# A change to a kernel

A Trainium2 kernel in raw Bass. Each change is traced through the code before it is run; then its result is given, and at the end why.

## The inputs

From the reference program:

~~~python
kernel_name = 'mk_conv_seq_d2_conv_nchw512_d00502'
_drawn_inputs = setup_inputs
def setup_inputs(seed: int = 0):
    np.random.seed(seed)
    _w = jnp.asarray
    def _rec_inputs():
        import jax
        import jax.numpy as jnp
        _gk = jax.random.key(seed)
        x = -9.26e-05 + 0.9999 * jax.random.normal(jax.random.fold_in(_gk, 1), (8, 512, 96, 96), jnp.float32)
        return x
    x = _rec_inputs()
    def _L0_conv_setup():
        import jax, jax.numpy as jnp
        import numpy as np
        N, C, H, W = (8, 512, 96, 96)
        CQK = C // 8
        NEG = -1e+30
        key = jax.random.key(seed)
        ks = jax.random.split(key, 8)
        s = 0.02
        return {'x': jax.random.normal(ks[0], (N, C, H, W), dtype=jnp.float32), 'wq': jax.random.normal(ks[1], (CQK, C), dtype=jnp.float32) * s, 'bq': jax.random.normal(ks[2], (CQK,), dtype=jnp.float32) * s, 'wk': jax.random.normal(ks[3], (CQK, C), dtype=jnp.float32) * s, 'bk': jax.random.normal(ks[4], (CQK,), dtype=jnp.float32) * s, 'wv': jax.random.normal(ks[5], (C, C), dtype=jnp.float32) * s, 'bv': jax.random.normal(ks[6], (C,), dtype=jnp.float32) * s, 'gamma': jnp.float32(0.5)}
    _L0_conv_all = _L0_conv_setup()
    _L0_conv_in = {k: v for k, v in _L0_conv_all.items() if k in ('wq', 'bq', 'wk', 'bk', 'wv', 'bv', 'gamma', )}
    del _L0_conv_all
    def _L1_conv_setup():
        import jax, jax.numpy as jnp
        import numpy as np
        import jax.scipy.linalg as jsl
        EPS = 0.001
        GROUP_SIZE = 16
        key = jax.random.key(seed)
        x = jax.random.normal(key, (32, 512, 56, 56), dtype=jnp.float32)
        return {'x': x}
    _L1_conv_all = _L1_conv_setup()
    _L1_conv_in = {k: v for k, v in _L1_conv_all.items() if k in ()}
    del _L1_conv_all
    return {
        "x": x,
        "L0_conv_wq": _L0_conv_in["wq"],
        "L0_conv_bq": _L0_conv_in["bq"],
        "L0_conv_wk": _L0_conv_in["wk"],
        "L0_conv_bk": _L0_conv_in["bk"],
        "L0_conv_wv": _L0_conv_in["wv"],
        "L0_conv_bv": _L0_conv_in["bv"],
        "L0_conv_gamma": _L0_conv_in["gamma"],
    }
def setup_inputs(seed=0):
    import zlib
    import numpy as np
    out = dict(_drawn_inputs(seed))
    spreads = {}
    factors = {'L0_conv_bq': 8.0, 'L0_conv_bk': 8.0, 'L0_conv_bv': 8.0}
    for name, (base, spread) in spreads.items():
        noise = np.random.default_rng([zlib.crc32(name.encode()), seed]).standard_normal(out[name].shape)
        drawn = base * np.exp(spread * noise) if base else spread * noise
        out[name] = jnp.asarray(drawn.astype(out[name].dtype))
    for name, factor in factors.items():
        out[name] = (out[name] * factor).astype(out[name].dtype)
    return out
~~~

## The kernel

This version passes the check below. Parts that the changes do not touch are left out, as marked.

~~~python
from contextlib import ExitStack
import numpy as np
import concourse.bass as bass
from concourse import mybir
def criss_cross_whitening_kernel(nc, x, wq_t, bq, wk_t, bk, wv_t, bv, gamma, out):
    F32 = mybir.dt.float32
    F16 = mybir.dt.float16
    F32R = mybir.dt.float32r
    ALU = mybir.AluOpType
    ACT = mybir.ActivationFunctionType
    AX = mybir.AxisListType
    N, C, H, W = x.shape
    P = 128
    HW = H * W
    D = wq_t.shape[1]
    KC = C // P
    TP = 256
    NT = HW // TP
    SUB = TP // P
    TQ = 384
    NQ = HW // TQ
    QS = 6
    R = 8
    NG = H // R
    LS = 128
    RT = 4
    NTR = 2 * H // RT
    TB = 512
    NB = HW // TB
    SB = TB // P
    GS, EPS = 16, 0.001
    GROUPS = C // GS
    BPC = P // GS
    GC = 2 * P + 2
    HALF_TOP = 2.0 ** 15
    ATT_UP = 2.0 ** 14
    QP = 6
    PX = HW // QP
    assert NG % QP == 0 and NG // 4 == 3 and NG % 6 == 0 and NQ % QS == 0 and NB % 3 == 0 and NG % 3 == 0
    assert H == W and NT % 6 == 0 and NB % 2 == 0 and NG % 4 == 0 and H % R == 0 and KC % 2 == 0
    PAIR_A = NT
    EARLY = {25: ((0, 0), (0, 1)), 26: ((0, 2), (0, 3)), 27: ((0, 4), (0, 5)), 28: ((0, 6), (0, 7)), 29: ((0, 8),),
             30: ((1, 0), (1, 1)), 31: ((1, 2), (1, 3)), 32: ((1, 4), (1, 5)), 33: ((0, 9), (1, 6)), 34: ((1, 7),)}
    EARLY_GROUPS = [group for t in sorted(EARLY) for group in EARLY[t]]
    NE = len(EARLY_GROUPS)
    GROUPS_LEFT = [(1, 8), (1, 9), (0, 10), (1, 10), (0, 11), (1, 11)]
    GROUPS_LEFT += [(cc, a) for cc in range(2) for a in range(NG, 2 * NG)]
    GROUPS_LEFT += [(cc, a) for cc in range(2, KC) for a in range(2 * NG)]
    NA = len(GROUPS_LEFT)
    DONE = [max(k for k, (c, a) in enumerate(GROUPS_LEFT) if c == cc) + 1 for cc in range(KC)]
    assert sorted(EARLY_GROUPS + GROUPS_LEFT) == [(cc, a) for cc in range(KC) for a in range(2 * NG)]
    PAIR_USES = PAIR_A + NA
    PAIR_READY = NA
    LINES = 2 * NG
    BANK_G = NTR
    BANK_USES = BANK_G + KC * NB
    UNITS = SUB * NT
    E_FIRST = 2
    C_SPLIT = E_FIRST + QP - 2
    C_FIRST = C_SPLIT + QP
    S_TILE = C_FIRST + QP + 2
    F_TILE = S_TILE + 2
    T_FIRST = F_TILE + 1
    TPT = 4
    X_AHEAD = 2
    R_LOAD = S_TILE
    R_BIAS = R_LOAD + 3
    Y_PIECE = 3 * TB
    YP = HW // Y_PIECE
    VS = 6
    TURNS = {DONE[0] + 1 + b // 2: ((0, b - b % 2), (0, b - b % 2 + 1)) for b in range(NB)}
    PRODUCTS = {k + 2: blocks for k, blocks in TURNS.items()}
    for cc in range(1, KC - 1):
        TURNS.update({DONE[cc] + 1 + b: ((cc, b),) for b in range(NB)})
        PRODUCTS.update({DONE[cc] + 4 + b: ((cc, b),) for b in range(NB)})
    RES = {k + 1 + VS: (blocks[0][0] + 2, p) for p in range(YP) for k, blocks in TURNS.items()
# ... lines 77 to 79 left out
    BIASED = KC * YP
    def first_group(t):
        if E_FIRST <= t < E_FIRST + QP:
            return (t - E_FIRST) * 2
        if C_FIRST <= t < C_FIRST + QP:
            return NG + (t - C_FIRST) * 2
        return None
    SMALL = 6
    CHAIN0 = 5
    BOUNDS = 14
    x_px = x.rearrange("n (k p) h w -> n p k (h w)", p=P)
    out_px = out.rearrange("n (k p) h w -> n k p (h w)", p=P)
    v_dram = nc.dram_tensor("v_dram", [N, KC, HW, 2, P], F16)
    y_dram = nc.dram_tensor("y_dram", [N, KC, P, HW], F32)
    v_rows = v_dram[:, :, :, :, :].rearrange("n k (y x) h c -> n k x y (h c)", x=W)
    v_cols = v_dram[:, :, :, :, :].rearrange("n k (y x) h c -> n k y x (h c)", x=W)
    v_tile = v_dram[:, :, :, :, :].rearrange("n k (q s) h c -> n q k (s h c)", s=SUB)
    gram_dram = nc.dram_tensor("gram_dram", [C, GC], F32)
    wmat_dram = nc.dram_tensor("wmat_dram", [GROUPS, GS, GS], F32)
    wbias_dram = nc.dram_tensor("wbias_dram", [GROUPS, GS], F32)
    ctx = ExitStack()
    with ctx:
        def sb(name, shape):
            return ctx.enter_context(nc.sbuf_tensor(name, shape, F32))
        def sem(name):
            return ctx.enter_context(nc.semaphore(name))
        qk = sb("qk", [P, 2, HW])
        att = sb("att", [P, 2, HW])
        wqk = sb("wqk", [P, KC, 2 * D])
        wv_hi = ctx.enter_context(nc.sbuf_tensor("wv_hi", [P, KC, C], F32R))
        wv_lo = ctx.enter_context(nc.sbuf_tensor("wv_lo", [P, KC, C], F32R))
        xt = sb("xt", [P, 2, KC, TP])
        xs = ctx.enter_context(nc.sbuf_tensor("xs", [P, 2, 2, KC, P], F32R))
        vbuf = ctx.enter_context(nc.sbuf_tensor("vbuf", [P, 2 * R * 2 * P], F16))
        ytr = ctx.enter_context(nc.sbuf_tensor("ytr", [P, 2, SB, GC], F16))
        vearly = ctx.enter_context(nc.sbuf_tensor("vearly", [P, R * 2 * P], F16))
        vin_early = [ytr[:, :, :, 0:2 * P].rearrange("p u s c -> p (u s) c"), vearly[:, :].rearrange("p (r c) -> p r c", r=R)]
        pbuf = sb("pbuf", [P, 2 * RT * H])
        pstage = pbuf[0:H, :].rearrange("p (v r i) -> p v r i", v=2, r=RT)
        ytr_slots = [ytr[:, 0, :, :], ytr[:, 1, :, :],
                     pbuf[:, :].bitcast(F16)[:, 0:SB * GC].rearrange("p (s c) -> p s c", s=SB)]
        xmax = sb("xmax", [P, NQ])
        ones_row = sb("ones_row", [1, P])
        ident = sb("ident", [P, P])
        off_diag = sb("off_diag", [H, H])
        stat = sb("stat", [P, 10, H])
        gram_sb = sb("gram_sb", [P, KC, GC])
        cst = sb("cst", [P, 26])
        vout = vbuf[:, :].rearrange("p (u k s h c) -> p u k s h c", u=2, k=KC, s=SUB, h=2)
        xt_halves = xt[:, :, :, :].bitcast(F16).rearrange("p u k t -> p u (k t)")
        xs_halves = xs[:, :, :, :, :].bitcast(F16).rearrange("p u h k c -> p u (h k c)")
        vbuf_halves = vbuf[:, :].rearrange("p (u c) -> p u c", u=2)
        vin = [place[:, u, :].rearrange("p (r c) -> p r c", r=R) for place in (xt_halves, xs_halves, vbuf_halves) for u in range(2)]
# ... lines 133 to 143 left out
        def row_piece(part, i):
            return part[:, i * PX:(i + 1) * PX]
        def col_piece(part, i):
            return part[:, i * R * H:(i + 1) * R * H].rearrange("p (l j) -> p l j", j=H)
        def qk_line(part, l):
            return part[0:D, l * H:(l + 1) * H]
        att_lines = att[0:H, :, :].rearrange("p o (l i) -> p (o l) i", i=H)
        att_parts = att[0:H, :, :].bitcast(F16).rearrange("p o (l h i) -> p (o l) h i", h=2, i=H)
        att4 = att[0:H, :, :].rearrange("p o (l i) -> p o l i", i=H)
        acc4 = qk[:, :, :].rearrange("p u (y x) -> p u y x", x=W)
        max_r, sum_r, max_c, sum_c, joint, fac_ct, fac_r, fac_c = (stat[0:H, i, :] for i in range(8))
        factor = stat[0:H, 6:8, :].rearrange("p o l -> p (o l)")
        shifted = stat[0:H, 8:10, :]
        bias_qk, gam = cst[:, 0:1], cst[:, 1:2]
# ... lines 158 to 162 left out
        pair = ctx.enter_context(nc.psum_tensor("pair", [P, 2, 2, 512], F32))
        bank = ctx.enter_context(nc.psum_tensor("bank", [P, 2, 512], F32))
        misc = ctx.enter_context(nc.psum_tensor("misc", [P, 2, 512], F32))
        gram_ps, stat_ps = misc[:, 0, :], misc[:, 1, :]
        def as_lines(two_banks):
            return two_banks.rearrange("p b (r i) -> p (b r) i", i=LS)[:, :, 0:H]
        agg_lines = [as_lines(pair[:, v, :, :]) for v in range(2)]
        e_lines = [as_lines(bank[:, :, :]), as_lines(misc[:, :, :])]
        early_lines = as_lines(misc[:, :, :])
# ... lines 172 to 180 left out
        xs_lo = sem("xs_lo")
        unit_read = sem("unit_read")
        pair_ready = sem("pair_ready")
        pair_free = sem("pair_free")
# ... lines 185 to 193 left out
        bank_free = sem("bank_free")
# ... lines 195 to 201 left out
        biased = sem("biased")
        v_stored = [sem(f"v_stored{u}") for u in range(2)]
        v_loaded = [sem(f"v_loaded{u}") for u in range(VS)]
        early_loaded = [sem(f"early_loaded{u}") for u in range(2)]
        early_ready = sem("early_ready")
        early_free = sem("early_free")
        group_max = sem("group_max")
        exp_done = sem("exp_done")
        masked = sem("masked")
        sums_done = sem("sums_done")
        stat_t = sem("stat_t")
        shift_done = sem("shift_done")
        shift_exp = sem("shift_exp")
        chain = sem("chain")
        factors = sem("factors")
        staged = sem("staged")
        acc_loaded = [[sem(f"acc_loaded{u}_{p}") for p in range(YP)] for u in range(2)]
        y_stored = [[sem(f"y_stored{u}_{p}") for p in range(YP)] for u in range(2)]
        ytr_free = [sem(f"ytr_free{u}") for u in range(3)]
        gram_added = sem("gram_added")
        gram_out = sem("gram_out")
# ... lines 223 to 233 left out
        FT = 2304
        FN = HW // FT
        FB = 384
        HFB = FT // FB // 2
        TPN = KC * FN
        FS = 4
        KEPT = 2 * FN
        TILES = N * KC * FN
# ... lines 242 to 262 left out
        def place(i):
            if i < KEPT:
                return N - 1, KC - 2 + i // FN, i % FN
            return (i - KEPT) // TPN, (i - KEPT) % TPN // FN, i % FN
        block = ctx.enter_context(nc.Block())
        @block.sync
        def _(sp):
# ... lines 270 to 277 left out
            for n in range(0, N):
                def load_x(t):
                    sp.dma_start(xt[:, t % 2, :, :], x_px[n, :, :, t * TP:(t + 1) * TP]).then_inc(x_loaded[t % 2], 16)
# ... lines 281 to 292 left out
                def load_residual(cc, p):
                    if cc < 2:
                        sp.wait_ge(lines_ready, n * LINES + LINES)
                    else:
                        sp.wait_ge(bank_ready, n * BANK_USES + (BANK_G + (cc - 2) * NB + p * 3 + 5))
                        sp.wait_ge(y_stored[cc % 2][p], n * (KC // 2 * 16) + 32)
                    sp.dma_start(qk[:, cc % 2, p * Y_PIECE:(p + 1) * Y_PIECE],
                                 x_px[n, :, cc, p * Y_PIECE:(p + 1) * Y_PIECE]).then_inc(acc_loaded[cc % 2][p], 16)
                def wait_rows_stored(g):
                    for u in range(2):
                        last = (3 * g + 2 - u) // 2
                        sp.wait_ge(v_stored[u], n * (8 * NT) + (last * 16 + 32))
                def load_early(j):
                    cc, g = EARLY_GROUPS[j]
                    if j >= 2:
                        sp.wait_ge(early_ready, n * NE + (j - 1))
                    wait_rows_stored(g)
                    sp.dma_start(vin_early[j % 2][0:H, :, :], v_rows[n, cc, :, g * R:(g + 1) * R, :]).then_inc(early_loaded[j % 2], 16)
                for t in range(X_AHEAD, NT):
                    sp.wait_ge(xs_lo, n * UNITS + (t - 1) * SUB)
                    load_x(t)
                    if 0 <= t - R_LOAD < 2 * YP:
                        load_residual(*divmod(t - R_LOAD, YP))
                    for group in EARLY.get(t - 1, ()):
                        load_early(EARLY_GROUPS.index(group))
                def load_v(k):
                    cc, a = GROUPS_LEFT[k]
                    o, g = divmod(a, NG)
                    if k >= VS:
                        sp.wait_ge(pair_ready, n * PAIR_READY + (k - VS + 1))
                    elif k == 2:
                        sp.wait_ge(unit_read, n * UNITS + (UNITS + 4))
                        wait_rows_stored(g)
                    elif k == 4:
                        for u in range(2):
                            sp.wait_ge(v_stored[u], n * (8 * NT) + (8 * NT + 16))
                    lines = (v_rows, v_cols)[o][n, cc, :, g * R:(g + 1) * R, :]
                    sp.dma_start(vin[k % VS][0:H, :, :], lines).then_inc(v_loaded[k % VS], 16)
                sp.wait_ge(xs_lo, n * UNITS + UNITS)
                for u in range(2):
                    sp.wait_ge(v_stored[u], n * (8 * NT) + (15 * 16 + 16))
                for k in range(NA):
                    load_v(k)
                    if k in RES:
                        load_residual(*RES[k])
            def load_y(n, cc, f):
                sp.dma_start(fy[:, f, :], y_dram[n, cc, :, f * FT:(f + 1) * FT]).then_inc(fy_loaded[f], 16)
# ... lines 340 to 374 left out
            for u in range(FS):
                sp.wait_ge(out_stored[u], 16 * TILES // FS + 16)
        @block.gpsimd
        def _(pool):
            pool.memset(ident[:, :], 1.0).then_inc(consts_made, 1)
            pool.memset(gram_sb[:, :, :], 0.0).then_inc(consts_made, 1)
            pool.memset(ones_sq, 1.0).then_inc(consts_made, 1)
            pool.memset(ones_row[:, :], 1.0).then_inc(consts_made, 1)
            pool.memset(off_diag[:, :], 1.0).then_inc(consts_made, 1)
            pool.wait_ge(consts_made, 5)
            pool.affine_select(out=ident[:, :], in_=ident[:, :], compare_op=ALU.is_equal, fill=0.0, base=0,
                               pattern=[[-1, P]], channel_multiplier=1).then_inc(consts_made, 1)
            pool.affine_select(out=off_diag[:, :], in_=off_diag[:, :], compare_op=ALU.not_equal, fill=0.0, base=0,
                               pattern=[[-1, H]], channel_multiplier=1).then_inc(consts_made, 1)
            pool.wait_ge(consts_made, 7)
            for n in range(0, N):
                def low_part(t, q):
                    pool.wait_ge(xs_hi, n * UNITS + t * SUB + (q + 1))
                    pool.tensor_tensor(xs[:, q, 1, :, :], xt[:, t % 2, :, q::SUB], xs[:, q, 0, :, :].bitcast(F32),
                                       ALU.subtract).then_inc(xs_lo, 1)
                def mask(g):
                    pool.wait_ge(exp_done, n * LINES + (NG + g + 1))
                    cols = att4[:, 1, g * R:(g + 1) * R, :]
                    pool.tensor_tensor(cols, cols, off_diag[:, :].unsqueeze(1).broadcast_to([H, R, H]), ALU.mult).then_inc(masked, 1)
                def stage(i):
                    if i < 2:
                        pool.wait_ge(factors, n * 2 + 2)
                    else:
                        pool.wait_ge(bank_ready, n * BANK_USES + (i - 1 + 2))
                    l = i * RT
                    pool.tensor_tensor(pstage[:, i % 2, :, :], att_lines[:, l:l + RT, :],
                                       factor[:, l:l + RT].unsqueeze(2).broadcast_to([H, RT, H]),
                                       ALU.mult).then_inc(staged, 1)
                for q in range(SUB):
                    low_part(0, q)
                for t in range(NT):
                    e, late = first_group(t), first_group(t - 1)
                    i = (t - T_FIRST) * TPT
                    if late is not None and late >= NG:
                        mask(late + 1 - NG)
                    if t + 1 < NT:
                        low_part(t + 1, 0)
                    for v in (2, 3):
                        if 0 <= i and i + v < NTR:
                            stage(i + v)
                    if e is not None and e >= NG:
                        mask(e - NG)
                    if t + 1 < NT:
                        low_part(t + 1, 1)
                    if t == F_TILE:
                        stage(0)
                        stage(1)
                    for v in (4, 5):
                        if 0 <= i and i + v < NTR:
                            stage(i + v)
        @block.scalar
        def _(act):
            act.sem_inc(qk_free, 2)
            for u in range(2):
                act.sem_inc(v_stored[u], 16)
                for p in range(YP):
                    act.sem_inc(y_stored[u][p], 16)
# ... lines 437 to 444 left out
            for n in range(0, N):
                def high_part(t, q):
                    act.wait_ge(x_loaded[t % 2], n * (NT * 8) + (t // 2 + 1) * 16)
                    act.wait_ge(unit_read, n * UNITS + t * SUB + (q + 3))
                    nc.scalar.copy(xs[:, q, 0, :, :], xt[:, t % 2, :, q::SUB]).then_inc(xs_hi, 1)
                def values_high(t):
                    u = t % 2
                    act.wait_ge(unit_read, n * UNITS + t * SUB + (SUB + 4))
                    act.wait_ge(v_stored[u], n * (8 * NT) + t // 2 * 16 + 16)
                    nc.scalar.activation(vout[:, u, :, :, 0, :].rearrange("p k s c -> p s k c"),
                                         pair[:, u, :, :].rearrange("p s (k c) -> p s k c", c=P),
                                         ACT.Identity, scale=v_up).then_inc(v_high, 1)
                def store_v(t):
                    act.wait_ge(pair_free, n * PAIR_USES + (t + 3))
                    act.dma_start(v_tile[n, t * P:(t + 1) * P, :, :],
                                  vout[:, t % 2, :, :, :, :].rearrange("p k s h c -> p k (s h c)")).then_inc(v_stored[t % 2], 16)
                def exponentials(e):
                    act.wait_ge(line_free, n * LINES + (e + 3))
                    flat = att[0:H, :, :].rearrange("p o i -> p (o i)")[:, e * R * H:(e + 1) * R * H]
                    nc.scalar.activation(flat, flat, ACT.Exp, scale=e_down[0:H, :]).then_inc(exp_done, 1)
                def turned_high(i):
                    act.wait_ge(bank_ready, n * BANK_USES + (i + 3))
                    nc.scalar.activation(att_parts[:, i * RT:(i + 1) * RT, 0, :],
                                         bank[0:H, i % 2, 0:RT * H].rearrange("p (r i) -> p r i", i=H),
                                         ACT.Copy, scale=ATT_UP).then_inc(bank_high, 1)
                def add_bias(cc, p):
                    act.wait_ge(acc_loaded[cc % 2][p], n * (KC // 2 * 16) + (cc // 2 * 16 + 16))
                    piece = qk[:, cc % 2, p * Y_PIECE:(p + 1) * Y_PIECE]
                    nc.scalar.activation(piece, piece, ACT.Identity, bias=out_bias[:, cc:cc + 1]).then_inc(biased, 1)
                for a, b in ((0, NQ // 2 - 3), (NQ // 2 - 3, NQ // 2)):
# ... lines 475 to 483 left out
                def qk_part(i):
                    nc.scalar.activation(row_piece(qk_hi, i), row_piece(qk_raw, i), ACT.Identity, scale=qk_up).then_inc(qk_high, 1)
                def qk_col_part(g):
                    act.wait_ge(lines_ready, n * LINES + (g + 1))
                    nc.scalar.activation(col_piece(qk_hi, g), raw_cols[:, g * R:(g + 1) * R, :],
                                         ACT.Identity, scale=qk_up).then_inc(qk_high, 1)
                def move(i, part, moved):
                    act.dma_start(moved[0:D, i * PX:(i + 1) * PX], part[D:2 * D, i * PX:(i + 1) * PX]).then_inc(keys_moved[i], 16)
                def move_high(i, o=0):
                    act.wait_ge(qk_high, n * (QP + NG) + (QP + 2 * i + 2 if o else i + 1))
                    move(i, qk_hi, k_hi)
                def move_low(i, o=0):
                    act.wait_ge(qk_low, n * (QP + NG) + (QP + 2 * i + 2 if o else i + 1))
                    move(i, qk_lo, k_lo)
                for u in range(2):
# ... lines 499 to 560 left out
                for cc in range(KC):
                    cu = cc % 2
                    for p in range(YP):
# ... lines 564 to 567 left out
                        for u in range(3):
                            act.wait_ge(bank_ready, n * BANK_USES + (BANK_G + cc * NB + p * 3 + u + 3))
                            act.wait_ge(ytr_free[u], n * (KC * NB // 3) + (cc * NB // 3 + p + 1))
                            nc.scalar.activation(ytr_slots[u][:, :, 0:P], turn_ps[u].rearrange("p (s c) -> p s c", c=P),
                                                 ACT.Copy, scale=y_up).then_inc(bank_high, 1)
# ... lines 573 to 586 left out
            def finish_act(before, u, i, n, cc, f):
                act.wait_ge(out_stored[u], before * (16 // FS) + (i // FS + 1) * 16)
                for b in range(HFB):
                    act.wait_ge(fin_ready[0], before * HFB + (i * HFB + b + 1))
                    nc.scalar.activation(fo[:, u, 2 * b * FB:(2 * b + 1) * FB], bank[:, (i * HFB + b) % 2, 0:FB],
                                         ACT.Identity, bias=wbias[:, cc:cc + 1]).then_inc(fin_free[0], 1)
                for e in range(2):
                    act.wait_ge(fin_free[e], before * HFB + ((i + 1) * HFB + 2))
                act.dma_start(out_px[n, cc, :, f * FT:(f + 1) * FT], fo[:, u, :]).then_inc(out_stored[u], 16)
# ... lines 596 to 603 left out
        def _(dve):
# ... lines 605 to 611 left out
            def link(ins):
                steps[0] += 1
                ins.then_inc(chain, 1)
                dve.wait_ge(chain, steps[0])
# ... lines 616 to 621 left out
            dve.wait_ge(weights_hi, 1)
            nc.vector.tensor_tensor(wv_lo[:, :, :], wv_gam, wv_hi[:, :, :].bitcast(F32), ALU.subtract).then_inc(weights_lo, 1)
            dve.wait_ge(norm_ready, 1)
            link(nc.vector.tensor_reduce(w_norm, stat_ps[:, 0:C], AX.X, ALU.max))
# ... lines 626 to 628 left out
            for n in range(0, N):
                def values_low(t):
                    u = t % 2
                    dve.wait_ge(v_high, n * NT + t + 1)
                    for q in range(SUB):
                        last = nc.vector.scalar_tensor_tensor(
                            vout[:, u, :, q, 1, :], pair[:, u, q, :].rearrange("p (k c) -> p k c", c=P), v_up,
                            vout[:, u, :, q, 0, :], ALU.mult, ALU.subtract)
                    last.then_inc(pair_free, 1)
                def line_max(e):
                    o, g = divmod(e, NG)
                    mx = max_r if o == 0 else max_c
                    dve.wait_ge(lines_ready, n * LINES + (e + 1))
                    nc.vector.tensor_reduce(mx[:, g * R:(g + 1) * R], e_lines[e % 2][0:H], AX.X, ALU.max).then_inc(group_max, 1)
                def line_minus(e):
                    o, g = divmod(e, NG)
                    mx = max_r if o == 0 else max_c
                    dve.wait_ge(group_max, n * LINES + (e + 1))
                    nc.vector.tensor_tensor(att4[:, o, g * R:(g + 1) * R, :], e_lines[e % 2][0:H],
                                            mx[:, g * R:(g + 1) * R].unsqueeze(2).broadcast_to([H, R, H]),
                                            ALU.subtract).then_inc(line_free, 1)
                def line_sum(e):
                    o, g = divmod(e, NG)
                    if o == 0:
                        dve.wait_ge(exp_done, n * LINES + (e + 1))
                    else:
                        dve.wait_ge(masked, n * NG + (g + 1))
                    nc.vector.tensor_reduce((sum_r, sum_c)[o][:, g * R:(g + 1) * R], att4[:, o, g * R:(g + 1) * R, :],
                                            AX.X, ALU.add).then_inc(sums_done, 1)
                def qk_rest(i):
                    dve.wait_ge(qk_high, n * (QP + NG) + (i + 1))
                    nc.vector.scalar_tensor_tensor(row_piece(qk_lo, i), row_piece(qk_raw, i), qk_up,
                                                   row_piece(qk_hi, i), ALU.mult, ALU.subtract).then_inc(qk_low, 1)
                def qk_col_rest(g):
                    dve.wait_ge(qk_high, n * (QP + NG) + (QP + g + 1))
                    nc.vector.scalar_tensor_tensor(col_piece(qk_lo, g), raw_cols[:, g * R:(g + 1) * R, :], qk_up,
                                                   col_piece(qk_hi, g), ALU.mult, ALU.subtract).then_inc(qk_low, 1)
                def accumulate_early(j):
                    cc, g = EARLY_GROUPS[j]
                    dve.wait_ge(biased, n * BIASED + (cc * YP + g * YP // NG + 1))
                    dve.wait_ge(early_ready, n * NE + (j + 1))
                    dst = acc4[:, cc, g * R:(g + 1) * R, :]
                    nc.vector.scalar_tensor_tensor(dst, early_lines, v_down, dst, ALU.mult, ALU.add).then_inc(early_free, 1)
                def accumulate(k):
                    cc, a = GROUPS_LEFT[k]
                    cu = cc % 2
                    o, g = divmod(a, NG)
                    if o == 0:
                        dve.wait_ge(biased, n * BIASED + (cc * YP + g * YP // NG + 1))
                    elif g == 0:
                        dve.wait_ge(pair_free, n * PAIR_USES + (PAIR_A + 2 + k))
                    dve.wait_ge(pair_ready, n * PAIR_READY + (k + 1))
                    l = g * R
                    dst = acc4[:, cu, l:l + R, :] if o == 0 else acc4[:, cu, :, l:l + R]
                    part = agg_lines[k % 2] if o == 0 else agg_lines[k % 2].rearrange("p r y -> p y r")
                    nc.vector.scalar_tensor_tensor(dst, part, v_down, dst, ALU.mult, ALU.add).then_inc(pair_free, 1)
                def turned_low(i):
                    dve.wait_ge(bank_high, n * BANK_USES + (i + 1))
                    nc.vector.scalar_tensor_tensor(
                        att_parts[:, i * RT:(i + 1) * RT, 1, :], bank[0:H, i % 2, 0:RT * H].rearrange("p (r i) -> p r i", i=H), ATT_UP,
                        att_parts[:, i * RT:(i + 1) * RT, 0, :], ALU.mult, ALU.subtract).then_inc(bank_free, 1)
                def small(k, ins, base):
                    ins.then_inc(chain, 1)
                    dve.wait_ge(chain, n * (SMALL + BOUNDS) + (CHAIN0 + base + k))
                for j in range(0, NQ // QS):
                    for u in range(QS):
                        dve.wait_ge(xq_loaded[u], n * (NQ // QS * 16) + j * 16 + 16)
# ... lines 696 to 724 left out
                for t in range(E_FIRST, NT):
# ... lines 726 to 745 left out
                    if t == S_TILE:
                        dve.wait_ge(stat_t, n * 2 + 1)
                        small(1, nc.vector.tensor_tensor(joint, max_r, max_ct, ALU.max), BOUNDS)
                        nc.vector.tensor_tensor(shifted[:, 0, :], max_r, joint, ALU.subtract).then_inc(shift_done, 1)
                        nc.vector.tensor_tensor(shifted[:, 1, :], max_ct, joint, ALU.subtract).then_inc(shift_done, 1)
                        dve.wait_ge(shift_exp, n + 1)
                        nc.vector.tensor_tensor(fac_r, sum_r, shifted[:, 0, :], ALU.mult).then_inc(chain, 1)
# ... lines 753 to 772 left out
                def y_low(cc, b):
                    dve.wait_ge(bank_high, n * BANK_USES + (BANK_G + cc * NB + b + 1))
                    nc.vector.scalar_tensor_tensor(ytr_slots[b % 3][:, :, P:2 * P], turn_ps[b % 3].rearrange("p (s c) -> p s c", c=P),
                                                   y_up, ytr_slots[b % 3][:, :, 0:P], ALU.mult, ALU.subtract).then_inc(bank_free, 1)
                def gram_add(cc):
                    dve.wait_ge(ytr_free[2], n * (KC * NB // 3) + ((cc + 1) * NB // 3 + 1))
                    nc.vector.scalar_tensor_tensor(gram_sb[:, cc, 2 * P:GC], gram_ps[:, 2 * P:GC], y_down,
                                                   gram_sb[:, cc, 2 * P:GC], ALU.mult, ALU.add)
                    nc.vector.scalar_tensor_tensor(gram_sb[:, cc, 0:2 * P], gram_ps[:, 0:2 * P], y_down2,
                                                   gram_sb[:, cc, 0:2 * P], ALU.mult, ALU.add).then_inc(gram_added, 1)
# ... lines 783 to 792 left out
            INV = 1.0 / (N * HW)
# ... lines 794 to 825 left out
            def finish_dve(before, u, i, cc):
                dve.wait_ge(out_stored[u], before * (16 // FS) + (i // FS + 1) * 16)
                for b in range(HFB):
                    dve.wait_ge(fin_ready[1], before * HFB + (i * HFB + b + 1))
                    nc.vector.tensor_scalar(fo[:, u, (2 * b + 1) * FB:(2 * b + 2) * FB], pair[:, (i * HFB + b) % 2, 0, 0:FB],
                                            wbias[:, cc:cc + 1], None, ALU.add).then_inc(fin_free[1], 1)
# ... lines 832 to 839 left out
        def _(pe):
# ... lines 841 to 852 left out
            last = nc.tensor.matmul(gram_ps[:, 2 * D:2 * D + 1], ones_sq, bqk_abs, start=True, stop=True)
            last.then_inc(norm_ready, 1)
            for n in range(0, N):
                def project_v(t, q):
                    if q == 0:
                        pe.wait_ge(pair_free, n * PAIR_USES + (t + 1))
                    pe.wait_ge(xs_lo, n * UNITS + t * SUB + (q + 1))
                    terms = [(xs[:, q, a, k, :], w[:, k, :]) for k in range(KC)
                             for a, w in ((1, wv_hi), (0, wv_lo), (0, wv_hi))]
                    for i, (lhs, rhs) in enumerate(terms):
                        last = nc.tensor.matmul(pair[:, t % 2, q, :], lhs, rhs, start=i == 0, stop=i == len(terms) - 1)
                    last.then_inc(unit_read, 1)
                def energies(e):
                    o, g = divmod(e, NG)
                    if e % SUB == 0:
                        pe.wait_ge(qk_low, n * (QP + NG) + (QP + g + 2 if o else e // SUB + 1))
                        pe.wait_ge(keys_moved[g // SUB], n * 64 + (o * 32 + 32))
                    if e == 1:
                        pe.wait_ge(gram_added, n * KC + 1)
                    pe.wait_ge(line_free, n * LINES + (e + 1))
                    for r in range(R):
                        l = g * R + r
                        parts = ((qk_lo, k_hi), (qk_hi, k_lo), (qk_hi, k_hi))
                        for i, (q, k) in enumerate(parts):
                            last = nc.tensor.matmul(e_lines[e % 2][0:H, r, :], qk_line(q, l), qk_line(k, l), start=i == 0, stop=i == 2)
                    last.then_inc(lines_ready, 1)
                def turn_attention(i):
                    pe.wait_ge(staged, n * NTR + (i + 1))
                    pe.wait_ge(bank_free, n * BANK_USES + (i + 1))
                    for r in range(RT):
                        last = nc.tensor.transpose(bank[0:H, i % 2, r * H:(r + 1) * H], pstage[:, i % 2, r, :], ident[0:H, 0:H])
                    last.then_inc(bank_ready, 1)
                def project_qk(t, u, load):
                    pe.wait_ge(xq_loaded[u], n * (NQ // QS * 16) + load * 16)
                    pe.wait_ge(bank_free, n * BANK_USES + 2)
                    pe.wait_ge(qk_free, n * NQ + t + 1)
                    for k in range(KC):
                        last = nc.tensor.matmul(bank[:, u % 2, 0:TQ], wqk[:, k, :], xq[:, u, k, :], start=k == 0, stop=k == KC - 1)
                    last.then_inc(qk_ready, 1)
                for j in range(0, NQ // QS - 1):
                    for u in range(QS):
                        project_qk(j * QS + u, u, j + 1)
                for t in range(NQ - QS, NQ):
                    if t == NQ - 2:
                        pe.wait_ge(bound_m, n * 2 + 1)
                        nc.tensor.transpose(stat_ps[0:1, 0:P], x_col, ident[:, :]).then_inc(bound_t, 1)
                    if t == NQ - 1:
                        pe.wait_ge(bound_m, n * 2 + 2)
                        nc.tensor.matmul(stat_ps[:, P:P + 1], ones_row[:, :], x_top[0:1, :], start=True, stop=True).then_inc(bound_t, 1)
                    project_qk(t, t % QS, NQ // QS)
                pe.wait_ge(qk_free, n * NQ + (NQ + 2))
                def aggregate_early(j):
                    cc, g = EARLY_GROUPS[j]
                    pe.wait_ge(bank_free, n * BANK_USES + (g * R // RT + R // RT + 2))
                    pe.wait_ge(early_loaded[j % 2], n * (NE // 2 * 16) + (j // 2 + 1) * 16)
                    pe.wait_ge(early_free, n * NE + (j + 1))
                    for r in range(R):
                        for i, (vh, ah) in enumerate(((1, 0), (0, 1), (0, 0))):
                            last = nc.tensor.matmul(early_lines[:, r, :], vin_early[j % 2][0:H, r, vh * P:(vh + 1) * P],
                                                    att_parts[:, g * R + r, ah, :], start=i == 0, stop=i == 2)
                    last.then_inc(early_ready, 1)
                for t in range(NT):
                    e = first_group(t)
                    i = (t - T_FIRST) * TPT
                    if e is not None:
                        energies(e)
# ... lines 919 to 927 left out
                    if t == S_TILE - 1:
                        pe.wait_ge(sums_done, n * LINES + LINES)
                        nc.tensor.transpose(stat_ps[0:H, 0:H], max_c, ident[0:H, 0:H])
                        nc.tensor.transpose(stat_ps[0:H, H:2 * H], sum_c, ident[0:H, 0:H]).then_inc(stat_t, 1)
                    if t == F_TILE - 1:
                        pe.wait_ge(chain, n * (SMALL + BOUNDS) + (CHAIN0 + BOUNDS + 6))
                        nc.tensor.transpose(stat_ps[0:H, 2 * H:3 * H], fac_ct, ident[0:H, 0:H]).then_inc(stat_t, 1)
                def aggregate(k):
                    cc, a = GROUPS_LEFT[k]
                    v = k % VS
                    if k == 0:
                        pe.wait_ge(bank_free, n * BANK_USES + (BANK_G + 2))
                    pe.wait_ge(v_loaded[v], n * (NA // VS * 16) + (k // VS + 1) * 16)
                    pe.wait_ge(pair_free, n * PAIR_USES + (PAIR_A + k + 1))
                    for r in range(R):
                        for i, (vh, ah) in enumerate(((1, 0), (0, 1), (0, 0))):
                            last = nc.tensor.matmul(agg_lines[k % 2][:, r, :],
                                                    vin[v][0:H, r, vh * P:(vh + 1) * P],
                                                    att_parts[:, a * R + r, ah, :], start=i == 0, stop=i == 2)
                    last.then_inc(pair_ready, 1)
                def turn(cc, b):
                    if b == 0:
                        pe.wait_ge(pair_free, n * PAIR_USES + (PAIR_A + 2 + DONE[cc]))
                    pe.wait_ge(bank_free, n * BANK_USES + (BANK_G + cc * NB + max(b, 2)))
                    for s in range(SB):
                        last = nc.tensor.transpose(turn_ps[b % 3][:, s * P:(s + 1) * P],
                                                   qk[:, cc % 2, (b * SB + s) * P:(b * SB + s + 1) * P], ident[:, :])
                    last.then_inc(bank_ready, 1)
                def products(cc, b):
                    if b == 0:
                        pe.wait_ge(gram_added, n * KC + (cc + 1))
                    pe.wait_ge(bank_free, n * BANK_USES + (BANK_G + cc * NB + b + 3))
                    for s in range(SB):
                        nc.tensor.matmul(gram_ps[:, 0:GC], ytr_slots[b % 3][:, s, 0:P], ytr_slots[b % 3][:, s, :],
                                         start=b == 0 and s == 0, stop=False, skip_group_check=True)
                        last = nc.tensor.matmul(gram_ps[:, 2 * P:GC], ytr_slots[b % 3][:, s, P:2 * P], ytr_slots[b % 3][:, s, 2 * P:GC],
                                                start=False, stop=b == NB - 1 and s == SB - 1, skip_group_check=True)
                    last.then_inc(ytr_free[b % 3], 1)
                for k in range(NA):
                    aggregate(k)
# ... lines 968 to 982 left out
            def finish(before, i, cc, src):
                for b in range(HFB):
                    for e, dst in enumerate((bank[:, (i * HFB + b) % 2, 0:FB], pair[:, (i * HFB + b) % 2, 0, 0:FB])):
                        pe.wait_ge(fin_free[e], before * HFB + (i * HFB + b + 1))
                        nc.tensor.matmul(dst, wmat[:, cc, :], src[:, (2 * b + e) * FB:(2 * b + e + 1) * FB],
                                         start=True, stop=True).then_inc(fin_ready[e], 1)
            def finish_loaded(before, i, cc, f):
                pe.wait_ge(fy_loaded[f], before * (16 // FS) + ((i - KEPT) // FS + 1) * 16)
                finish(before, i, cc, fy[:, f, :])
# ... lines 992 to 1000 left out
def kernel(**inputs):
# ... lines 1002 to 1014 left out
    args = [nc.dram_tensor(name, a.shape, mybir.dt.from_np(a.dtype), kind="ExternalInput").ap()
            for name, a in arrays.items()]
    out = nc.dram_tensor("out", arrays["x"].shape, mybir.dt.float32, kind="ExternalOutput")
# ... lines 1018 to 1021 left out
~~~

## The check

Each version is built for the chip and then run in the instruction-level simulator with its race detector on. The run must end, and the outputs must be finite and agree with the reference within bounds. A version can fail by a data race, a semaphore race, a deadlock, NaN or inf, wrong values, a read of memory that it has not written, or a refusal by the build. The simulator fills memory that was never written with NaN and refuses most reads of bytes that still belong to an earlier tile.

## Change 1, to the kernel above

~~~diff
--- before.py
+++ after.py
@@ -40,15 +40,21 @@
     assert H == W and NT % 6 == 0 and NB % 2 == 0 and NG % 4 == 0 and H % R == 0 and KC % 2 == 0
     PAIR_A = NT
     EARLY = {25: ((0, 0), (0, 1)), 26: ((0, 2), (0, 3)), 27: ((0, 4), (0, 5)), 28: ((0, 6), (0, 7)), 29: ((0, 8),),
-             30: ((1, 0), (1, 1)), 31: ((1, 2), (1, 3)), 32: ((1, 4), (1, 5)), 33: ((0, 9), (1, 6)), 34: ((1, 7),)}
+             30: ((1, 1), (1, 0)), 31: ((1, 3), (1, 2)), 32: ((1, 5), (1, 4)), 33: ((0, 9), (1, 6)), 34: ((1, 7),)}
     EARLY_GROUPS = [group for t in sorted(EARLY) for group in EARLY[t]]
     NE = len(EARLY_GROUPS)
-    GROUPS_LEFT = [(1, 8), (1, 9), (0, 10), (1, 10), (0, 11), (1, 11)]
+    GROUPS_LEFT = [(1, 8), (1, 9), (0, 10), (0, 11), (1, 10), (1, 11)]
     GROUPS_LEFT += [(cc, a) for cc in range(2) for a in range(NG, 2 * NG)]
     GROUPS_LEFT += [(cc, a) for cc in range(2, KC) for a in range(2 * NG)]
     NA = len(GROUPS_LEFT)
     DONE = [max(k for k, (c, a) in enumerate(GROUPS_LEFT) if c == cc) + 1 for cc in range(KC)]
     assert sorted(EARLY_GROUPS + GROUPS_LEFT) == [(cc, a) for cc in range(KC) for a in range(2 * NG)]
+    assert all(j % 2 == a % 2 for groups in (EARLY_GROUPS, GROUPS_LEFT) for j, (_, a) in enumerate(groups))
+    GAP = P - H
+    def filled(a):
+        return slice(GAP, P) if a % 2 else slice(0, H)
+    def spanned(a):
+        return slice(0, P) if a % 2 else slice(0, H)
     PAIR_USES = PAIR_A + NA
     PAIR_READY = NA
     LINES = 2 * NG
@@ -114,8 +120,9 @@
         ytr = ctx.enter_context(nc.sbuf_tensor("ytr", [P, 2, SB, GC], F16))
         vearly = ctx.enter_context(nc.sbuf_tensor("vearly", [P, R * 2 * P], F16))
         vin_early = [ytr[:, :, :, 0:2 * P].rearrange("p u s c -> p (u s) c"), vearly[:, :].rearrange("p (r c) -> p r c", r=R)]
-        pbuf = sb("pbuf", [P, 2 * RT * H])
+        pbuf = sb("pbuf", [P, 2 * RT * P])
         pstage = pbuf[0:H, :].rearrange("p (v r i) -> p v r i", v=2, r=RT)
+        gaps = pstage[:, :, :, 0:GAP]
         ytr_slots = [ytr[:, 0, :, :], ytr[:, 1, :, :],
                      pbuf[:, :].bitcast(F16)[:, 0:SB * GC].rearrange("p (s c) -> p s c", s=SB)]
         xmax = sb("xmax", [P, NQ])
@@ -148,7 +155,7 @@
         def qk_line(part, l):
             return part[0:D, l * H:(l + 1) * H]
         att_lines = att[0:H, :, :].rearrange("p o (l i) -> p (o l) i", i=H)
-        att_parts = att[0:H, :, :].bitcast(F16).rearrange("p o (l h i) -> p (o l) h i", h=2, i=H)
+        att_parts = att[:, :, :].bitcast(F16).rearrange("p o (l h i) -> p (o l) h i", h=2, i=H)
         att4 = att[0:H, :, :].rearrange("p o (l i) -> p o l i", i=H)
         acc4 = qk[:, :, :].rearrange("p u (y x) -> p u y x", x=W)
         max_r, sum_r, max_c, sum_c, joint, fac_ct, fac_r, fac_c = (stat[0:H, i, :] for i in range(8))
@@ -209,6 +216,7 @@
         exp_done = sem("exp_done")
         masked = sem("masked")
         sums_done = sem("sums_done")
+        slot_gaps = sem("slot_gaps")
         stat_t = sem("stat_t")
         shift_done = sem("shift_done")
         shift_exp = sem("shift_exp")
@@ -307,7 +315,7 @@
                     if j >= 2:
                         sp.wait_ge(early_ready, n * NE + (j - 1))
                     wait_rows_stored(g)
-                    sp.dma_start(vin_early[j % 2][0:H, :, :], v_rows[n, cc, :, g * R:(g + 1) * R, :]).then_inc(early_loaded[j % 2], 16)
+                    sp.dma_start(vin_early[j % 2][filled(g), :, :], v_rows[n, cc, :, g * R:(g + 1) * R, :]).then_inc(early_loaded[j % 2], 16)
                 for t in range(X_AHEAD, NT):
                     sp.wait_ge(xs_lo, n * UNITS + (t - 1) * SUB)
                     load_x(t)
@@ -323,11 +331,11 @@
                     elif k == 2:
                         sp.wait_ge(unit_read, n * UNITS + (UNITS + 4))
                         wait_rows_stored(g)
-                    elif k == 4:
+                    elif k == 3:
                         for u in range(2):
                             sp.wait_ge(v_stored[u], n * (8 * NT) + (8 * NT + 16))
                     lines = (v_rows, v_cols)[o][n, cc, :, g * R:(g + 1) * R, :]
-                    sp.dma_start(vin[k % VS][0:H, :, :], lines).then_inc(v_loaded[k % VS], 16)
+                    sp.dma_start(vin[k % VS][filled(a), :, :], lines).then_inc(v_loaded[k % VS], 16)
                 sp.wait_ge(xs_lo, n * UNITS + UNITS)
                 for u in range(2):
                     sp.wait_ge(v_stored[u], n * (8 * NT) + (15 * 16 + 16))
@@ -378,6 +386,7 @@
         def _(pool):
             pool.memset(ident[:, :], 1.0).then_inc(consts_made, 1)
             pool.memset(gram_sb[:, :, :], 0.0).then_inc(consts_made, 1)
+            pool.memset(vin_early[1][0:GAP, :, :], 0.0)
             pool.memset(ones_sq, 1.0).then_inc(consts_made, 1)
             pool.memset(ones_row[:, :], 1.0).then_inc(consts_made, 1)
             pool.memset(off_diag[:, :], 1.0).then_inc(consts_made, 1)
@@ -402,9 +411,11 @@
                     else:
                         pool.wait_ge(bank_ready, n * BANK_USES + (i - 1 + 2))
                     l = i * RT
-                    pool.tensor_tensor(pstage[:, i % 2, :, :], att_lines[:, l:l + RT, :],
+                    pool.tensor_tensor(pstage[:, i % 2, :, GAP:P], att_lines[:, l:l + RT, :],
                                        factor[:, l:l + RT].unsqueeze(2).broadcast_to([H, RT, H]),
                                        ALU.mult).then_inc(staged, 1)
+                pool.wait_ge(ytr_free[2], n * (KC * NB // 3) + 1)
+                pool.memset(gaps, 0.0)
                 for q in range(SUB):
                     low_part(0, q)
                 for t in range(NT):
@@ -427,6 +438,12 @@
                     for v in (4, 5):
                         if 0 <= i and i + v < NTR:
                             stage(i + v)
+                pool.wait_ge(xs_lo, n * UNITS + UNITS)
+                pool.memset(vin[1][0:GAP, :, :], 0.0).then_inc(slot_gaps, 1)
+                pool.wait_ge(unit_read, n * UNITS + (UNITS + 4))
+                pool.memset(vin[3][0:GAP, :, :], 0.0).then_inc(slot_gaps, 1)
+                pool.wait_ge(v_stored[1], n * (8 * NT) + (8 * NT + 16))
+                pool.memset(vin[5][0:GAP, :, :], 0.0).then_inc(slot_gaps, 1)
         @block.scalar
         def _(act):
             act.sem_inc(qk_free, 2)
@@ -464,8 +481,9 @@
                     nc.scalar.activation(flat, flat, ACT.Exp, scale=e_down[0:H, :]).then_inc(exp_done, 1)
                 def turned_high(i):
                     act.wait_ge(bank_ready, n * BANK_USES + (i + 3))
-                    nc.scalar.activation(att_parts[:, i * RT:(i + 1) * RT, 0, :],
-                                         bank[0:H, i % 2, 0:RT * H].rearrange("p (r i) -> p r i", i=H),
+                    side = spanned(i * RT // R)
+                    nc.scalar.activation(att_parts[side, i * RT:(i + 1) * RT, 0, :],
+                                         bank[side, i % 2, 0:RT * H].rearrange("p (r i) -> p r i", i=H),
                                          ACT.Copy, scale=ATT_UP).then_inc(bank_high, 1)
                 def add_bias(cc, p):
                     act.wait_ge(acc_loaded[cc % 2][p], n * (KC // 2 * 16) + (cc // 2 * 16 + 16))
@@ -684,9 +702,10 @@
                     nc.vector.scalar_tensor_tensor(dst, part, v_down, dst, ALU.mult, ALU.add).then_inc(pair_free, 1)
                 def turned_low(i):
                     dve.wait_ge(bank_high, n * BANK_USES + (i + 1))
+                    side = spanned(i * RT // R)
                     nc.vector.scalar_tensor_tensor(
-                        att_parts[:, i * RT:(i + 1) * RT, 1, :], bank[0:H, i % 2, 0:RT * H].rearrange("p (r i) -> p r i", i=H), ATT_UP,
-                        att_parts[:, i * RT:(i + 1) * RT, 0, :], ALU.mult, ALU.subtract).then_inc(bank_free, 1)
+                        att_parts[side, i * RT:(i + 1) * RT, 1, :], bank[side, i % 2, 0:RT * H].rearrange("p (r i) -> p r i", i=H), ATT_UP,
+                        att_parts[side, i * RT:(i + 1) * RT, 0, :], ALU.mult, ALU.subtract).then_inc(bank_free, 1)
                 def small(k, ins, base):
                     ins.then_inc(chain, 1)
                     dve.wait_ge(chain, n * (SMALL + BOUNDS) + (CHAIN0 + base + k))
@@ -877,10 +896,12 @@
                             last = nc.tensor.matmul(e_lines[e % 2][0:H, r, :], qk_line(q, l), qk_line(k, l), start=i == 0, stop=i == 2)
                     last.then_inc(lines_ready, 1)
                 def turn_attention(i):
+                    g = i * RT // R
                     pe.wait_ge(staged, n * NTR + (i + 1))
                     pe.wait_ge(bank_free, n * BANK_USES + (i + 1))
                     for r in range(RT):
-                        last = nc.tensor.transpose(bank[0:H, i % 2, r * H:(r + 1) * H], pstage[:, i % 2, r, :], ident[0:H, 0:H])
+                        last = nc.tensor.transpose(bank[spanned(g), i % 2, r * H:(r + 1) * H],
+                                                   pstage[:, i % 2, r, 0 if g % 2 else GAP:P], ident[0:H, 0:H])
                     last.then_inc(bank_ready, 1)
                 def project_qk(t, u, load):
                     pe.wait_ge(xq_loaded[u], n * (NQ // QS * 16) + load * 16)
@@ -908,8 +929,8 @@
                     pe.wait_ge(early_free, n * NE + (j + 1))
                     for r in range(R):
                         for i, (vh, ah) in enumerate(((1, 0), (0, 1), (0, 0))):
-                            last = nc.tensor.matmul(early_lines[:, r, :], vin_early[j % 2][0:H, r, vh * P:(vh + 1) * P],
-                                                    att_parts[:, g * R + r, ah, :], start=i == 0, stop=i == 2)
+                            last = nc.tensor.matmul(early_lines[:, r, :], vin_early[j % 2][spanned(g), r, vh * P:(vh + 1) * P],
+                                                    att_parts[spanned(g), g * R + r, ah, :], start=i == 0, stop=i == 2)
                     last.then_inc(early_ready, 1)
                 for t in range(NT):
                     e = first_group(t)
@@ -937,13 +958,15 @@
                     v = k % VS
                     if k == 0:
                         pe.wait_ge(bank_free, n * BANK_USES + (BANK_G + 2))
+                    if k < VS and a % 2:
+                        pe.wait_ge(slot_gaps, n * (VS // 2) + (k // 2 + 1))
                     pe.wait_ge(v_loaded[v], n * (NA // VS * 16) + (k // VS + 1) * 16)
                     pe.wait_ge(pair_free, n * PAIR_USES + (PAIR_A + k + 1))
                     for r in range(R):
                         for i, (vh, ah) in enumerate(((1, 0), (0, 1), (0, 0))):
                             last = nc.tensor.matmul(agg_lines[k % 2][:, r, :],
-                                                    vin[v][0:H, r, vh * P:(vh + 1) * P],
-                                                    att_parts[:, a * R + r, ah, :], start=i == 0, stop=i == 2)
+                                                    vin[v][spanned(a), r, vh * P:(vh + 1) * P],
+                                                    att_parts[spanned(a), a * R + r, ah, :], start=i == 0, stop=i == 2)
                     last.then_inc(pair_ready, 1)
                 def turn(cc, b):
                     if b == 0:
~~~

### Trace

1. Hunks in order.
 - Tables: `EARLY` swaps pairs at t=30..32; `GROUPS_LEFT` swaps k=3 and k=4; a parity assert; `GAP`=32, `filled`, `spanned`.
 - `pbuf` grows from 3072 to 4096 bytes per partition; `pstage` rows become 128 wide; `gaps` views columns 0:32.
 - `att_parts` covers 128 partitions; new semaphore `slot_gaps`.
 - Early and main loads go to partitions 32:128 for odd groups; the `v_stored` wait moves from k==4 to k==3.
 - Pool: memsets of `vin_early[1]`, `gaps`, and vin[1], vin[3], vin[5]; `stage` writes columns 32:128.
 - `turned_high`, `turned_low`, `turn_attention`, `aggregate_early`, `aggregate` use 128 partitions for odd groups; `aggregate` waits on `slot_gaps`.

2. Parity. Early j=0..8 are (0,0)..(0,8). Then (1,1) is j=9, (1,0) 10, (1,3) 11, (1,2) 12, (1,5) 13, (1,4) 14, (0,9) 15, (1,6) 16, (1,7) 17. All match. The left list: a=8,9,10,11,10,11 at k=0..5, then 12 upward at k=6, 12 again at k=18, 0 at k=30 and at k=54. All match. NA=78 and `DONE` stays 18, 30, 54, 78. VS=6 is even, so slots 1, 3, 5 hold odd groups only, as does `vin_early[1]`. The assert passes.

3. Does a reordered group read v rows not yet stored? Group g covers tiles 3g..3g+2. k=0,1 need tiles up to 29; the wait 15*16+16=256 covers 15 stores per parity plus 16 initial. k=2 (g=10) calls `wait_rows_stored(10)`. k=3 is now (0,11), tiles 33..35; it waits for 8*36+16=304, all 18 stores of each parity. k=4,5 follow it, and their vbuf slots are free by it. Those stores depend on no later load, so no cycle appears. The early pairs swap inside one t, and their `biased` thresholds are equal: g=0,1 give 0, 2,3 give 1, 4,5 give 2. Closed.

4. Transpose operands. For i, g=i//2 is a itself, so parity equals that of a. Odd: input `pstage[:, i % 2, r, 0:P]`, 96 partitions by 128 columns; output 128 partitions by 96 columns at r*96, at most 1536 bytes in one bank. Rows 0..31 come from gap columns, rows 32..127 are attention. Even: 96 by 96. `turned_high` copies those 128 rows and `turned_low` subtracts, giving zeros in both halves of rows 0..31. All operands start at partition 0, PSUM and SBUF inputs alike. The `bank_ready`/`bank_free` pair still separates the engines; it counts instructions, so the fourth quadrant is guarded with the rest.

5. Who writes the gaps before PE reads? `pool.memset(gaps, 0.0)` at the head of each n. `stage` follows on Pool and increments `staged`, on which PE waits. The Trainium skill warns that Pool's cores do not form a barrier between instructions, but each core goes through its own instructions in order and `staged` completes only when all eight cores are done, so the memset is done too. The bytes of stage and gap are disjoint, so Pool itself needs no wait between them.

6. Does the memset hit live bytes of `ytr_slots[2]`, which is the first 2064 bytes of `pbuf`? Its two trailing columns lie at bytes 512, 1028, 1544 and 2060, now all within gap columns. The wait `ytr_free[2] >= n*24+1` means all 24 products of each earlier n on that slot have finished, with one initial increment; ACT's wait for cc=0, p=0 uses the same value. The old stages overwrote these columns too (3072 bytes), so they must be rewritten every n after staging; that writer is in left-out lines. In the old layout they already touched both staging slots (slot 1 began at 1536), so a writer ordered after both old slots is also ordered after the new ones. ACT's own overwrite waits on `bank_ready` past BANK_G, hence after all transposes.

7. Can that wait hang? PE issues the products of n before any project_v of n+1, and the tail of n on ACT and DVE waits on nothing Pool does in n+1. For n=0 the initial increment must exist for ACT as well. No cycle is visible.

8. Gap memsets in vin. vin[1] is xt[:,1]: tile 35 is its last, and xs_lo at n*72+72 follows both its readers. vin[3] is xs[:,1]: `high_part` needs unit j-2 read at count j+3, so the initial value is 4, and UNITS+4 means every project_v is read. vin[5] is vout[:,1]: v_stored[1] at 304 means tile 35's store is complete. DMAs into the slots write 32:128 only, disjoint from 0:32. PE waits slot_gaps n*3+1, +2, +3 at k=1, 3, 5. Later loads at k=7, 9, ... leave 0:32 alone. Next n's overwrites of those slots come after PE's reads, which follow `slot_gaps`.

9. `vin_early[1]`: the memset has no increment, but later Pool increments (`xs_lo`, `staged`) reach PE long before j=1. `consts_made` still reaches 5 and 7. Odd j writes 32:128 only, so the zeros persist over n.

10. Are att partitions 96:128 used by something live? Transposition begins after all energies and sums, when the q and k parts have been consumed. Whether some constant sits there is in lines 133-143 and 158-162, left out. The swapped or reused bytes in next n follow aggregate reads that already guard 0:96.

11. Arithmetic: an odd contraction is 32 zero rows plus 96 true rows, the same sum. Zero times zero is finite, all 128 rows written in both operands. Even groups read 0:96 only.

12. Space, bytes per partition: qk and att 147456; wqk 2048; wv_hi, wv_lo 16384; xt, xs, vbuf 24576; ytr 4128; vearly 4096; pbuf 4096; xmax 96; ones_row and ident 1024; off_diag 384; stat 3840; gram_sb 4128; cst 104. Sum 212360, against about 208 KiB (about 212,800). It fits by a few hundred, provided left-out lines only make views; the other names there (xq, fy, fo, wmat) may be views, which the print does not settle.

13. Weighing. The riskiest new access is the gap memset over `ytr_slots[2]`; `pool.wait_ge(ytr_free[2], n * (KC * NB // 3) + 1)` closes it. Second is the narrow space margin, then an unseen setup alias of `pbuf` or att. Nothing printed leads to a failure, so the forecast is a pass.

Verdict before the run: it passes the check (chance of passing: 83 in 100).

### Result

The version passed the check. It also gave the right result on a Trainium2 chip.

## Why change 1 passed

A near version failed with a data race:

~~~text
RaceCondition: Single-core race (core 0)
READ(v_dram) without proper synchronization with prior op WRITE(v_dram) that updates v_stored1 to 288, but this READ only waited on v_stored1 >= 272. Both are SDMA packets (numbered per (queue, engine) ring, over the whole run, in the order their producers registered them): prior is packets on HWDGE queue of Activation (qActDynamicHW) engines 0,1,2,3,4,5,6,7,8,9,10,11,12,13,14,15 (#57 on engine 0); current is packets on HWDGE queue of SP (qSPDynamicHW) engines 0,1,2,3,4,5,6,7,8,9,10,11,12,13,14,15 (#101 on engine 0): different DMA queues, and nothing but a waited semaphore orders packets acros [cut]
[cut]
~~~

From that version to this one:

~~~diff
--- before.py
+++ after.py
@@ -332,5 +332,5 @@
                         sp.wait_ge(unit_read, n * UNITS + (UNITS + 4))
                         wait_rows_stored(g)
-                    elif k == 4:
+                    elif k == 3:
                         for u in range(2):
                             sp.wait_ge(v_stored[u], n * (8 * NT) + (8 * NT + 16))
~~~

The easiest place to break was the swap of k=3 and k=4 in `GROUPS_LEFT`. SP issues `load_v` in list order, so `(0, 11)` now loads at k=3. Group 11 reads tiles 33..35 from `v_dram`. At k=2, `wait_rows_stored(10)` reaches only 288 on `v_stored[0]` and 272 on `v_stored[1]`, which covers tiles up to 32. Tile 33 is an odd tile, and its store raises `v_stored1` to 288 in the first image.

The near version kept the full wait at `elif k == 4:`. Its message shows a WRITE that raises `v_stored1` to 288 against a READ that waited only for 272. That is likely tile 33's store against the load of `(0, 11)`.

With `elif k == 3:` the same load first waits for `n * (8 * NT) + (8 * NT + 16)`, which is 304 in the first image: 16 at the start plus 18 stores of 16 on each parity. Every tile's store has then landed, and k=4 and k=5 follow on the same queue.

The rule comes from the message and from the Trainium skill's DMA engine page: the queues do not order one DMA's read after another DMA's write; a wait on the write's completion semaphore does. In the kernel before the change, k=3 held `(1, 10)`, so the wait at k=4 came in time.

The trace in hindsight. The forecast was right. Step 3 decided it: it placed tiles 33..35 at k=3 and found the wait of 304 there, and the near run shows what its absence does. The recount agrees: 256 covers tiles up to 29, `DONE` is 18, 30, 54, 78, the trailing columns at bytes 512, 1028, 1544 and 2060 lie in gap columns, and the space sum is 212360 with a few hundred bytes left. Steps 6, 7, 10 and 12 rested partly on left-out lines: the rewriting of the trailing columns, the initial increments, what lives in att partitions 96:128, and whether the unseen names are views. The pass settles the build's space and, for this run, the others; the chip run gave the right result too.

To carry over. When a change reorders a list whose entries are loaded by position, recompute for each moved entry which stores it reads, and check that the wait keyed to a literal position such as `k == 4` still comes before the first load that needs it.
